# A change to a kernel

A Trainium2 kernel in raw Bass. Each change is traced through the code before it is run; then its result is given, and at the end why.

## The inputs

From the reference program:

~~~python
kernel_name = 'mk_perceiver_d2_seqx_r2_3ed189'
~~~

The reference program's inputs, by name, type and shape:

~~~text
x: float32 [8, 64, 512]
ctx_768: float32 [8, 1601, 384]
mask_BxS2_bk0: bool [8, 1601]
mask_BxS_bf1: bool [8, 64]
mask_BxS2_bf1: bool [8, 1601]
L0_xattn_ln_x_g: float32 [384]
L0_xattn_ln_x_b: float32 [384]
L0_xattn_ln_l_g: float32 [512]
L0_xattn_ln_l_b: float32 [512]
L0_xattn_qn_g: float32 [64]
L0_xattn_kn_g: float32 [64]
L0_xattn_Wq: float32 [512, 512]
L0_xattn_Wkv: float32 [1024, 384]
L0_xattn_Wlkv: float32 [1024, 512]
L0_xattn_Wo: float32 [512, 512]
L0_xattn_bo: float32 [512]
L0_attn_qkv_w: float32 [512, 1536]
L0_attn_qkv_b: float32 [1536]
L0_attn_out_w: float32 [512, 512]
L0_attn_out_b: float32 [512]
L0_ffn_Wg_s: float32 [1024, 512]
L0_ffn_Wu_s: float32 [1024, 512]
L0_ffn_Wd_s: float32 [512, 1024]
L0_ffn_Wg: float32 [8, 1024, 512]
L0_ffn_Wu: float32 [8, 1024, 512]
L0_ffn_Wd: float32 [8, 512, 1024]
L0_ffn_Wr: float32 [8, 512]
L0_ffn_rb: float32 [8]
L1_xattn_Wq: float32 [512, 128]
L1_xattn_Wk: float32 [384, 128]
L1_xattn_Wv: float32 [384, 512]
L1_xattn_W_film_in: float32 [512, 1024]
L1_xattn_b_film_in: float32 [1024]
L1_xattn_W_film_out: float32 [512, 1024]
L1_xattn_b_film_out: float32 [1024]
L1_xattn_g_norm_in: float32 [512]
L1_xattn_b_norm_in: float32 [512]
L1_xattn_g_norm_out: float32 [512]
L1_xattn_b_norm_out: float32 [512]
L1_xattn_g_ffn: float32 [512]
L1_xattn_b_ffn: float32 [512]
L1_xattn_W1: float32 [512, 2048]
L1_xattn_b1: float32 [2048]
L1_xattn_W2: float32 [2048, 512]
L1_xattn_b2: float32 [512]
L1_xattn_log_dt: float32 [512]
L1_xattn_A_re: float32 [512, 64]
L1_xattn_A_im: float32 [512, 64]
L1_xattn_C_re: float32 [512, 64]
L1_xattn_C_im: float32 [512, 64]
L1_xattn_D_skip: float32 [512]
L1_xattn_mod_gate: float32 []
L1_attn_wq: float32 [512, 512]
L1_attn_wk: float32 [512, 32]
L1_attn_wv: float32 [512, 32]
L1_attn_wo: float32 [512, 512]
L1_ffn_Wr: float32 [512, 8]
L1_ffn_W1: float32 [8, 512, 2048]
L1_ffn_W2: float32 [8, 2048, 512]
~~~

## The kernel

This version passes the check below. Parts that the changes do not touch are left out, as marked.

~~~python
from contextlib import ExitStack
import numpy as np
import concourse.bass as bass
from concourse import mybir
ALU = mybir.AluOpType
ACT = mybir.ActivationFunctionType
AXX = mybir.AxisListType.X
F32 = mybir.dt.float32
F32R = mybir.dt.float32r
BF16 = mybir.dt.bfloat16
U8 = mybir.dt.uint8
P = 128
NB, SEQ, D = 8, 64, 512
TOK = NB * SEQ
NT = TOK // P
KD = D // P
CTX, DC = 1601, 384
# ... lines 18 to 20 left out
CT = CFULL + 1
KEYS = CTX + SEQ
EPS = 1e-5
MASKED = -1e30
FIRST = 1
class Steps:
    def __init__(self, eng, sem, base=0):
        self.eng, self.sem, self.n, self.base = eng, sem, 0, base
    def did(self, ins):
        ins.then_inc(self.sem, 1)
        self.n += 1
    def wait(self):
        self.eng.wait_ge(self.sem, self.base + self.n)
# ... lines 34 to 37 left out
class Core:
    def __init__(self, nc, ctx, dram, out, debug):
        self.nc, self.dram, self.out, self.debug = nc, dram, out, debug
        self.ident = ctx.enter_context(nc.sbuf_tensor("ident", [P, P], F32))
        self.eps = ctx.enter_context(nc.sbuf_tensor("eps", [P, 1], F32))
        self.zero = ctx.enter_context(nc.sbuf_tensor("zero", [P, 1, 1], F32))
        self.kern = ctx.enter_context(nc.sbuf_tensor("kern", [P, KD, SEQ], F32))
# ... lines 45 to 49 left out
class Stage:
# ... lines 51 to 60 left out
    def sb(self, name, shape, dt=F32):
        return self.ctx.enter_context(self.nc.sbuf_tensor(f"{self.name}_{name}", shape, dt))
    def ps(self, name, shape, dt=F32):
        return self.ctx.enter_context(self.nc.psum_tensor(f"{self.name}_{name}", shape, dt))
    def sem(self, name):
        self.sems.append(self.nc.alloc_semaphore(f"{self.name}_{name}"))
        return self.sems[-1]
# ... lines 68 to 76 left out
class Norm:
# ... lines 78 to 84 left out
        self.own, self.inverted = s.sem(f"{name}_own"), s.sem(f"{name}_inverted")
    def on_vector(self, dve, src, dst, turn=0):
# ... lines 87 to 93 left out
        dve.reciprocal(self.rstd[:], self.rstd[:]).then_inc(self.inverted, 1)
# ... lines 95 to 108 left out
def transpose_tokens(pe, turned_psum, src, ident, ready, filled, drained=None, n=NT):
    pe.wait_ge(*ready)
    for t in range(n):
        if drained is not None and t >= 2:
            pe.wait_ge(drained, t - 1)
        for k in range(KD):
            last = pe.transpose(turned_psum[t % 2][:, k, :], src[:, t, k * P:(k + 1) * P], ident)
        last.then_inc(filled, 1)
def xattn0_queries(g, q_T, kl_T):
    nc, d = g.nc, g.dram
    with Stage(nc, "a1") as s:
# ... lines 120 to 131 left out
        turned = [s.ps(f"turned{i}", [P, KD, P]) for i in range(2)]
        proj = [s.ps(f"proj{i}", [P, D]) for i in range(2)]
        back = [s.ps(f"back{i}", [P, KD, P]) for i in range(2)]
# ... lines 135 to 150 left out
        def _(dve):
# ... lines 152 to 164 left out
            for n in range(2 * NT):
# ... lines 166 to 168 left out
                dve.tensor_reduce(ss[:, n % 2, :], sq[:, n % 2, :].rearrange("p (h c) -> p h c", h=8),
                                  AXX, ALU.add).then_inc(summed, 1)
# ... lines 171 to 174 left out
                if n < NT:
                    own.did(ins)
                    own.wait()
                    ins = dve.tensor_tensor(h, h, qk[:].unsqueeze(1).to_broadcast([P, 8, 64]), ALU.mult)
                ins.then_inc(heads_made, 1)
        def put_back(act, n):
# ... lines 181 to 183 left out
            act.activation(dst[:, :, t * P:(t + 1) * P], back[n % 2][:], ACT.Copy).then_inc(back_out, 1)
# ... lines 185 to 199 left out
        def _(pe):
            transpose_tokens(pe, turned, g.hn, g.ident[:], (norm.normed, 2 * NT), turned_full, turned_out)
            pe.wait_ge(turned_out, NT)
            for n in range(2 * NT + 1):
# ... lines 204 to 211 left out
                if n >= 1:
# ... lines 213 to 216 left out
                    for k in range(KD):
                        last = pe.transpose(back[m % 2][:, k, :], heads[:, m % 2, k * P:(k + 1) * P], g.ident[:])
                    last.then_inc(back_full, 1)
def xattn0_context(g, q_T, kl_T, latent_probs):
    nc, d = g.nc, g.dram
    PAIRS = 4
    PER_RING = CT * 2 + PAIRS * 4
# ... lines 224 to 228 left out
    with Stage(nc, "a2") as s:
# ... lines 230 to 250 left out
        total = s.sb("total", [P, 2])
        inv = s.sb("inv", [P, 2])
        probs_T = s.sb("probs_T", [P, CT, D])
        mixed = s.sb("mixed", [P, KC, D])
        wk = mixed
        ring = [s.ps(f"ring{i}", [P, 4, P]) for i in range(3)]
        ks = [s.ps(f"ks{i}", [P, D]) for i in range(2)]
        mix = [s.ps(f"mix{i}", [P, D]) for i in range(KC)]
# ... lines 259 to 264 left out
        ring_full, ring_out = s.sem("ring_full"), s.sem("ring_out")
# ... lines 266 to 271 left out
        row_top, exped, probs_ready = s.sem("row_top"), s.sem("exped"), s.sem("probs_ready")
# ... lines 273 to 318 left out
        def _(pool):
# ... lines 320 to 327 left out
            with pool.Fori(0, NB // 2) as i:
                for par in range(2):
                    b = i * 2 + par
                    for n, (lo, hi) in enumerate(GROUPS):
# ... lines 332 to 338 left out
                        pool.tensor_tensor(part, part, gain[0:m].unsqueeze(1).to_broadcast([m, hi - lo, DC]),
                                           ALU.mult).then_inc(pool_own, 1)
                        pool.wait_ge(pool_own, b * PER + (n + 3))
                        pool.tensor_tensor(part, part, bias[0:m].unsqueeze(1).to_broadcast([m, hi - lo, DC]),
# ... lines 343 to 346 left out
                    pool.tensor_scalar(mask[:, 0:CTX], mask8[:, par, :], -MASKED, MASKED, ALU.mult,
# ... lines 348 to 355 left out
        def _(dve):
# ... lines 357 to 378 left out
            def normalise_group(own, b, par, n):
# ... lines 380 to 382 left out
                own.did(dve.reciprocal(rstd[0:m, lo:hi], rstd[0:m, lo:hi]))
# ... lines 384 to 388 left out
            def sum_squares(b, par, t):
                m, i = size(t), (par * CT + t) % 2
                dve.wait_ge(squared, b * CT + (t + 1))
                dve.tensor_reduce(ss[0:m, i, :], keys[0:m, i, :].rearrange("p (h c) -> p h c", h=8),
                                  AXX, ALU.add).then_inc(summed, 1)
# ... lines 394 to 401 left out
            def take_scores(own, b, par, pair, c):
# ... lines 403 to 406 left out
                dve.tensor_tensor_reduce(out=probs[:, pair % 2, lo:hi], in0=ks[(par * PER_KS + n) % 2][:, 0:hi - lo],
                                         in1=mask[:, lo:hi], scale=1.0, scalar=-3e38, op0=ALU.add, op1=ALU.max,
                                         accum_out=top4[:, pair % 2, c:c + 1]).then_inc(ks_out, 1)
            def scale_probs(own, b, pair):
                dve.wait_ge(exped, b * PAIRS + (pair + 1))
                own.did(dve.reciprocal(inv[:, pair % 2:pair % 2 + 1], total[:, pair % 2:pair % 2 + 1]))
# ... lines 413 to 415 left out
            with dve.Fori(0, NB // 2) as i:
                for par in range(2):
# ... lines 418 to 433 left out
                    for pair in range(PAIRS):
# ... lines 435 to 439 left out
                        dve.tensor_reduce(neg_top[:, pair % 2:pair % 2 + 1], top4[:, pair % 2, :], AXX, ALU.max,
# ... lines 441 to 444 left out
        def _(act):
# ... lines 446 to 449 left out
            act.activation(wk_high[:], wk[:], ACT.Copy).then_inc(wk_high_ready, 1)
            def put_context(b, par, t):
# ... lines 452 to 457 left out
                act.activation(xn_T[:, (par * CT + t) % 2, :, 0:m], ring[(par * PER_RING + n) % 3][:, 0:KC, 0:m],
                               ACT.Copy).then_inc(ring_out, 1)
                if t % 2 == 0:
                    act.wait_ge(ring_out, b * PER_RING + (n + 1 + 3))
                    act.activation(xn_high[:, (par * CT + t) % 2, :, 0:m], xn_T[:, (par * CT + t) % 2, :, 0:m],
                                   ACT.Copy).then_inc(high_ready, 1)
# ... lines 464 to 480 left out
            def put_keys(b, par, t):
                m, n = size(t), turn(t, 1)
                act.wait_ge(ring_full, b * PER_RING + (n + 1) + FIRST)
                act.activation(k_T[:, :, t * P:t * P + m], ring[(par * PER_RING + n) % 3][:, :, 0:m],
                               ACT.Copy).then_inc(ring_out, 1)
            def exponentials(b, pair):
                act.wait_ge(row_top, b * PAIRS + (pair + 1))
                act.activation(probs[:, pair % 2, :], probs[:, pair % 2, :], ACT.Exp,
                               bias=neg_top[:, pair % 2:pair % 2 + 1],
                               accum_out=total[:, pair % 2:pair % 2 + 1]).then_inc(exped, 1)
            def put_probs(b, par, pair):
                for q in range(4):
                    n = 2 * CT + pair * 4 + q
                    bank = ring[(par * PER_RING + n) % 3]
                    act.wait_ge(ring_full, b * PER_RING + (n + 1) + FIRST)
                    cols = slice(pair * P, (pair + 1) * P)
                    if q < 3:
                        act.activation(probs_T[:, 4 * q:4 * q + 4, cols], bank[:], ACT.Copy).then_inc(ring_out, 1)
                    else:
                        act.activation(probs_T[0:CLAST, CFULL, cols], bank[0:CLAST, 0, :], ACT.Copy)
                        act.activation(latent_probs[:, bass.ds(b, 1), cols], bank[0:SEQ, 1, :].unsqueeze(1),
                                       ACT.Copy).then_inc(ring_out, 1)
            def put_mixed(b):
                act.wait_ge(mix_stored, b * (16 * KC) + FIRST)
                for f in range(KC):
                    act.wait_ge(mix_full, b * KC + (f + 1))
                    act.activation(mixed[:, f, :], mix[f][:], ACT.Copy).then_inc(mix_out, 1)
# ... lines 508 to 531 left out
        def _(pe):
# ... lines 533 to 535 left out
            def turn_context(b, par, t):
# ... lines 537 to 540 left out
                for k in range(KC):
                    last = pe.transpose(ring[(par * PER_RING + n) % 3][:, k, 0:m], xn[0:m, par, t, k * P:(k + 1) * P],
                                        g.ident[0:m, 0:m])
# ... lines 544 to 552 left out
            def turn_keys(b, par, t):
# ... lines 554 to 556 left out
                for k in range(4):
                    last = pe.transpose(ring[(par * PER_RING + n) % 3][:, k, 0:m],
                                        keys[0:m, (par * CT + t) % 2, k * P:(k + 1) * P], g.ident[0:m, 0:m])
                last.then_inc(ring_full, 1)
            def scores(b, par, pair):
# ... lines 562 to 566 left out
            def turn_probs(b, par, pair):
                pe.wait_ge(probs_ready, b * PAIRS + (pair + 1))
                for q in range(4):
                    n = 2 * CT + pair * 4 + q
                    bank = ring[(par * PER_RING + n) % 3]
                    pe.wait_ge(ring_out, b * PER_RING + (n + 1))
                    if q < 3:
                        for j in range(4):
                            t = 4 * q + j
                            last = pe.transpose(bank[:, j, :], probs[:, pair % 2, t * P:(t + 1) * P], g.ident[:])
                    else:
                        pe.transpose(bank[0:CLAST, 0, :], probs[:, pair % 2, CFULL * P:CTX], g.ident[:])
                        last = pe.transpose(bank[0:SEQ, 1, :], probs[:, pair % 2, CTX:KEYS], g.ident[:])
                    last.then_inc(ring_full, 1)
            with pe.Fori(0, NB // 2) as i:
                for par in range(2):
# ... lines 583 to 592 left out
                    scores(b, par, 0)
                    for pair in range(PAIRS):
                        if pair + 1 < PAIRS:
                            scores(b, par, pair + 1)
                        turn_probs(b, par, pair)
                    pe.wait_ge(ring_out, b * PER_RING + (PER_RING + 3))
                    for f in range(KC):
                        pe.wait_ge(mix_out, b * KC + FIRST)
                        for t in range(CT):
                            m = size(t)
                            last = pe.matmul(mix[f][:], xn[0:m, par, t, f * P:(f + 1) * P], probs_T[0:m, t, :],
                                             start=(t == 0), stop=(t == CT - 1))
                        last.then_inc(mix_full, 1)
def xattn0_output(g, latent_probs):
    nc, d = g.nc, g.dram
    with Stage(nc, "a3") as s:
# ... lines 609 to 614 left out
        o_T = s.sb("o_T", [P, 4, TOK])
        proj = [s.ps(f"proj{i}", [P, D]) for i in range(2)]
        heads = [s.ps(f"heads{i}", [P, TOK]) for i in range(2)]
# ... lines 618 to 630 left out
        def _(pool):
            pool.wait_ge(w_in, 64)
            pool.tensor_tensor(g.x[:], g.x[:], bo[:].unsqueeze(1).to_broadcast([P, NT, D]),
                               ALU.add).then_inc(biased, 1)
        @block.tensor
        def _(pe):
# ... lines 637 to 661 left out
            for t in range(NT):
                if t >= 2:
                    pe.wait_ge(y_out, t - 1)
                for k in range(KD):
                    last = pe.matmul(proj[t % 2][:], o_T[:, k, t * P:(t + 1) * P], wo[:, k, :],
# ... lines 667 to 669 left out
        def _(act):
            for b in range(NB):
                act.wait_ge(v_full, b + 1)
                act.activation(lat_v[:, b, :], proj[b % 2][0:SEQ, :], ACT.Copy).then_inc(v_out, 1)
            for pair in range(4):
                act.wait_ge(heads_full, pair + 1)
                act.activation(o_T[:, pair, :], heads[pair % 2][:], ACT.Copy).then_inc(heads_out, 1)
        @block.vector
        def _(dve):
            dve.wait_ge(biased, 1)
            for t in range(NT):
                dve.wait_ge(y_full, t + 1)
                dve.tensor_tensor(g.x[:, t, :], proj[t % 2][:], g.x[:, t, :], ALU.add).then_inc(y_out, 1)
def causal_attention(g, name, w_dram, n_k, rope, v_dram, v_cols, wo_dram, bias_dram, scale):
    nc, d = g.nc, g.dram
    H, HD = 16, 32
    NQK = 4 + n_k
    NPROJ = NQK * (2 if rope else 1)
    with Stage(nc, name) as s:
        w = s.sb("w", [P, KD, NPROJ * P])
# ... lines 690 to 702 stand in the diff
            cos = s.sb("cos", [P, TOK])
            sin = s.sb("sin", [P, TOK])
        else:
# ... lines 706 to 718 stand in the diff
        dve_own = s.sem("dve_own")
        block = s.block()
# ... lines 721 to 727 stand in the diff
            sp.dma_start(w[:], d[w_dram]).then_inc(w_in, 16)
            sp.dma_start(wv[:], d[v_dram]).then_inc(w_in, 16)
            sp.dma_start(wo[:], d[wo_dram]).then_inc(w_in, 16)
            if rope:
                sp.dma_start(cos[:], d["rope_cos"]).then_inc(w_in, 16)
                sp.dma_start(sin[:], d["rope_sin"]).then_inc(w_in, 16)
            else:
# ... lines 735 to 750 stand in the diff
                                   ALU.add).then_inc(biased, 1)
        @block.vector
        def _(dve):
            own = Steps(dve, dve_own)
            norm.on_vector(dve, g.x, g.hn)
            dve.wait_ge(w_in, W_IN)
            if rope:
                for n in range(NQK):
                    u = R_PROJ + 2 * n
                    dve.wait_ge(ring_full, u + 1)
                    own.did(dve.tensor_tensor(qk_T[:, n, :], flat(ring[u % 4]), cos[:], ALU.mult))
                    own.wait()
                    dve.sem_inc(ring_out, 1)
                    dve.wait_ge(ring_full, u + 2)
                    own.did(dve.tensor_tensor(half[:], flat(ring[(u + 1) % 4]), sin[:], ALU.mult))
                    own.wait()
                    dve.sem_inc(ring_out, 1)
                    dve.tensor_tensor(qk_T[:, n, :], qk_T[:, n, :], half[:], ALU.add).then_inc(heads_ready, 1)
                    dve.wait_ge(heads_ready, n + 1)
            else:
                for n in range(NQK):
                    u = R_PROJ + n
                    dve.wait_ge(ring_full, u + 1)
                    own.did(dve.tensor_scalar(qk_T[:, n, :], flat(ring[u % 4]), bias[:, n:n + 1], None, ALU.add))
                    own.wait()
                    dve.sem_inc(ring_out, 1)
            for t in range(NT):
                u = R_V + t
                dve.wait_ge(ring_full, u + 1)
                part = flat(ring[u % 4])[:, 0:v_cols]
                if rope:
                    own.did(dve.tensor_copy(v[:, t, :], part))
                else:
                    own.did(dve.tensor_tensor(v[:, t, :], part, bias_v[:], ALU.add))
# ... lines 785 to 811 stand in the diff
                dve.wait_ge(ring_full, R_Y + t + 1)
                dve.tensor_tensor(g.x[:, t, :], flat(ring[(R_Y + t) % 4]), g.x[:, t, :], ALU.add).then_inc(x_out, 1)
        @block.scalar
        def _(act):
            norm.on_scalar(act, g.eps[:])
# ... lines 817 to 832 stand in the diff
        def _(pe):
            pe.wait_ge(norm.normed, NT)
            for t in range(NT):
                for k in range(KD):
                    last = pe.transpose(ring[t][:, k, :], g.hn[:, t, k * P:(k + 1) * P], g.ident[:])
                last.then_inc(ring_full, 1)
            pe.wait_ge(w_in, W_IN)
            for n in range(NPROJ):
                u = R_PROJ + n
                pe.wait_ge(ring_out, max(u - 3, NT))
                col = (n // 2 + n % 2 * NQK) if rope else n
                for k in range(KD):
                    last = pe.matmul(flat(ring[u % 4]), w[:, k, col * P:(col + 1) * P], g.hT[:, k, :],
                                     start=(k == 0), stop=(k == KD - 1))
                last.then_inc(ring_full, 1)
            for t in range(NT):
                u = R_V + t
                pe.wait_ge(ring_out, u - 3)
                for k in range(KD):
                    last = pe.matmul(flat(ring[u % 4])[:, 0:v_cols], g.hT[:, k, t * P:(t + 1) * P], wv[:, k, :],
                                     start=(k == 0), stop=(k == KD - 1))
                last.then_inc(ring_full, 1)
            pe.wait_ge(ring_out, R_TILE)
# ... lines 856 to 889 stand in the diff
                u = R_Y + t
                for k in range(KD):
                    last = pe.matmul(flat(ring[u % 4]), o_T[:, k, t * P:(t + 1) * P], wo[:, k, :],
                                     start=(k == 0), stop=(k == KD - 1))
                last.then_inc(ring_full, 1)
def flat(bank):
    return bank[:].rearrange("p k n -> p (k n)")
E_N = 8
TOP = 2
def choose(dve, own, probs, above, equal, before, rank, chosen):
    mine = probs[:].unsqueeze(3).to_broadcast([P, NT, E_N, E_N])
    other = probs[:].unsqueeze(2).to_broadcast([P, NT, E_N, E_N])
    own.did(dve.tensor_tensor(above[:], other, mine, ALU.is_gt))
    own.did(dve.tensor_tensor(equal[:], other, mine, ALU.is_equal))
    own.wait()
    flat_equal = equal[:].rearrange("p t e f -> p t (e f)")
    own.did(dve.tensor_tensor(flat_equal, flat_equal, before[:].unsqueeze(1).to_broadcast([P, NT, E_N * E_N]),
# ... lines 907 to 910 left out
    own.did(dve.tensor_reduce(rank[:], above[:], AXX, ALU.add))
# ... lines 912 to 916 left out
def shared_and_routed_experts(g):
# ... lines 918 to 925 left out
    with Stage(nc, "c") as s:
# ... lines 927 to 931 left out
        before = s.sb("before", [P, E_N * E_N])
# ... lines 933 to 944 left out
        up = [s.ps(f"up{i}", [P, TOK]) for i in range(4)]
        y = [s.ps(f"y{i}", [P, D]) for i in range(NT)]
# ... lines 947 to 993 left out
        def _(dve):
# ... lines 995 to 1004 left out
            for t in range(NT):
                dve.wait_ge(h_high_ready, t + 1)
                r = slice(t * P, (t + 1) * P)
# ... lines 1008 to 1010 left out
            dve.tensor_tensor(probs[:], up[3][:, 0:NT * E_N].rearrange("p (t e) -> p t e", t=NT),
                              bias[:].unsqueeze(1).to_broadcast([P, NT, E_N]), ALU.add).then_inc(biased, 1)
# ... lines 1013 to 1036 left out
        def _(act):
            norm.on_scalar(act, g.eps[:])
            for t in range(NT):
                act.wait_ge(turned_full, t + 1)
                act.activation(g.hT[:, :, t * P:(t + 1) * P], y[t][:].rearrange("p (k n) -> p k n", k=KD),
                               ACT.Copy).then_inc(turned_out, 1)
            for t in range(NT):
                act.wait_ge(turned_out, t + 1)
                act.activation(h_high[:, :, t * P:(t + 1) * P], g.hT[:, :, t * P:(t + 1) * P],
                               ACT.Copy).then_inc(h_high_ready, 1)
            def split(e, m):
                act.wait_ge(w_in[m % LANDING], e * (16 * FC // LANDING) + (m // LANDING + 1) * 16)
                act.wait_ge(down_done, nth(e, m, BEGIN - SPLIT)) if not (isinstance(e, int) and e == 0) else None
                act.activation(w_high[:, m % SPLIT], arrived[:, m % LANDING], ACT.Copy).then_inc(high_ready, 1)
# ... lines 1051 to 1055 left out
            def gate(e, m, more):
# ... lines 1057 to 1064 left out
                act.activation(hidden_high[:, i, :], hidden[:, i, :], ACT.Copy).then_inc(hidden_high_ready, 1)
            in_chunks(act, gate, lambda e: None, lambda: ss.waves_on_scalar(act))
        @block.tensor
        def _(pe):
            pe.sem_inc(down_done, BEGIN)
            pe.wait_ge(norm.normed, NT)
            for t in range(NT):
                for k in range(KD):
                    last = pe.transpose(y[t][:, k * P:(k + 1) * P], g.hn[:, t, k * P:(k + 1) * P], g.ident[:])
# ... lines 1074 to 1082 left out
            def wide(e, m):
# ... lines 1084 to 1086 left out
                for part, bank, signal in ((GATE, up[i], gate_full), (UP, up[2 + i], up_full)):
                    for k in range(KD):
                        r = slice(k * P, (k + 1) * P)
                        last = product(pe, bank[:], (w_high[:, m % SPLIT, part, r], w_low[:, m % SPLIT, part, r]),
                                       (h_high[:, k, :], h_low[:, k, :]), k, KD - 1)
                    last.then_inc(signal, 1)
            def down(e, m):
# ... lines 1094 to 1097 left out
                for t in range(NT):
                    r = slice(t * P, (t + 1) * P)
# ... lines 1100 to 1108 left out
def capacity_experts(g):
# ... lines 1110 to 1116 left out
    with Stage(nc, "f") as s:
# ... lines 1118 to 1120 left out
        before = s.sb("before", [P, E_N * E_N])
        slots = s.sb("slots", [P, CAP])
        earlier = s.sb("earlier", [P, NT, TOK])
# ... lines 1124 to 1143 left out
        acc = [s.ps(f"acc{t}", [P, D]) for t in range(NT)]
        ring = [s.ps(f"ring{i}", [P, 512]) for i in range(2)]
        side = [s.ps(f"side{i}", [P, 512]) for i in range(2)]
# ... lines 1147 to 1150 left out
        exped, gates_ready, rows_full, rows_out = (s.sem("exped"), s.sem("gates_ready"), s.sem("rows_full"),
# ... lines 1152 to 1154 left out
        ring_full, ring_out = s.sem("ring_full"), s.sem("ring_out")
# ... lines 1156 to 1174 left out
        def _(pool):
# ... lines 1176 to 1183 left out
            pool.affine_select(out=earlier[:], in_=earlier[:], compare_op=ALU.is_gt, fill=0.0, base=0,
                               pattern=[[P, NT], [-1, TOK]], channel_multiplier=1).then_inc(pool_own, 1)
        @block.vector
        def _(dve):
# ... lines 1188 to 1195 left out
            own.did(dve.tensor_reduce(stat[:], logits, AXX, ALU.max))
            own.wait()
            dve.tensor_tensor(probs[:], logits, stat[:].unsqueeze(2).to_broadcast([P, NT, E_N]),
                              ALU.subtract).then_inc(centred, 1)
            dve.wait_ge(exped, 1)
            own.did(dve.tensor_reduce(stat[:], probs[:], AXX, ALU.add))
            own.wait()
            own.did(dve.reciprocal(stat[:], stat[:]))
            own.wait()
            own.did(dve.tensor_tensor(probs[:], probs[:], stat[:].unsqueeze(2).to_broadcast([P, NT, E_N]), ALU.mult))
# ... lines 1206 to 1254 left out
        def _(act):
# ... lines 1256 to 1258 left out
            for t in range(NT):
                act.wait_ge(turned_full, t + 1)
                act.activation(g.hT[:, :, t * P:(t + 1) * P], acc[t][:].rearrange("p (k n) -> p k n", k=KD),
                               ACT.Copy).then_inc(turned_out, 1)
            act.wait_ge(centred, 1)
            act.activation(probs[:], probs[:], ACT.Exp).then_inc(exped, 1)
            act.wait_ge(pool_own, 5)
            for e in range(E_N):
                act.wait_ge(rows_full, e + 1)
                act.activation(gate_rows[:, e, :], acc[e % NT][:], ACT.Copy).then_inc(rows_out, 1)
            with act.Fori(0, E_N) as e:
                for n, (lo, hi) in enumerate(TRIPLES):
                    act.wait_ge(ring_full, e * N_RING + (n + 1))
                    act.activation(hidden[:, lo:hi, :], ring[n % 2][:, 0:(hi - lo) * CAP]
                                   .rearrange("p (m n) -> p m n", m=hi - lo), ACT.Relu).then_inc(ring_out, 1)
                for j, (lo, hi) in enumerate(((0, 3), (3, 4))):
                    n = len(TRIPLES) + j
                    act.wait_ge(ring_full, e * N_RING + (n + 1))
                    act.activation(y_T[:, lo:hi, :], ring[n % 2][:, 0:(hi - lo) * CAP]
                                   .rearrange("p (m n) -> p m n", m=hi - lo), ACT.Copy).then_inc(ring_out, 1)
        @block.tensor
        def _(pe):
# ... lines 1281 to 1283 left out
            for t in range(NT):
                for k in range(KD):
                    last = pe.transpose(acc[t][:, k * P:(k + 1) * P], g.hn[:, t, k * P:(k + 1) * P], g.ident[:])
# ... lines 1287 to 1295 left out
            for e in range(E_N):
                if e >= NT:
                    pe.wait_ge(rows_out, e - NT + 1)
                for t in range(NT):
                    last = pe.transpose(acc[e % NT][:, t * P:(t + 1) * P], gate[:, t, e:e + 1].to_broadcast([P, P]),
                                        g.ident[:])
# ... lines 1302 to 1306 left out
            with pe.Fori(0, E_N) as e:
# ... lines 1308 to 1317 left out
                for j in range(2):
                    m = P if j == 0 else REST
                    pe.wait_ge(side_out, e * N_SIDE + (1 + j) + FIRST)
                    for t in range(NT):
                        last = pe.transpose(side[j][0:m, t * P:(t + 1) * P], pick_gate[:, t, j * P:j * P + m],
                                            g.ident[:])
# ... lines 1324 to 1326 left out
                for n, (lo, hi) in enumerate(TRIPLES):
                    pe.wait_ge(ring_out, e * N_RING + (n - 1 if n >= 2 else 0) + FIRST)
                    for m in range(lo, hi):
                        for k in range(KD):
                            last = pe.matmul(ring[n % 2][:, (m - lo) * CAP:(m - lo + 1) * CAP],
# ... lines 1332 to 1335 left out
                for j, (lo, hi) in enumerate(((0, 3), (3, 4))):
                    n = len(TRIPLES) + j
                    pe.wait_ge(ring_out, e * N_RING + len(TRIPLES) + FIRST)
                    for m in range(lo, hi):
                        for k in range(FC):
                            last = pe.matmul(ring[n % 2][:, (m - lo) * CAP:(m - lo + 1) * CAP],
# ... lines 1342 to 1345 left out
                for j in range(2):
                    m = P if j == 0 else REST
                    pe.wait_ge(side_out, e * N_SIDE + (3 + j) + FIRST)
                    for k in range(KD):
                        last = pe.transpose(side[j][0:m, k * P:(k + 1) * P], y_T[:, k, j * P:j * P + m], g.ident[:])
# ... lines 1351 to 1362 left out
class StateSpace:
# ... lines 1364 to 1374 left out
        self.loaded, self.own = s.sem("ss_loaded"), s.sem("ss_own")
# ... lines 1376 to 1384 left out
    def steps_on_scalar(self, act):
        act.wait_ge(self.loaded, 96)
        act.activation(self.dt[:], self.dt[:], ACT.Exp).then_inc(self.dt_ready, 1)
    def waves_on_scalar(self, act):
        v = self.v
        act.wait_ge(self.phased, 1)
        act.activation(v["er"][:], v["ar"][:], ACT.Exp).then_inc(self.waved, 1)
        act.activation(v["rs"][:], v["rs"][:], ACT.Sin).then_inc(self.waved, 1)
        act.activation(v["rc"][:], v["rc"][:], ACT.Sin).then_inc(self.waved, 1)
    def on_vector(self, dve):
        dve.wait_ge(self.inverse_in, 1)
        dve.reciprocal(self.v["t2"][:], self.v["t2"][:]).then_inc(self.inverse_out, 1)
    def on_gpsimd(self, pool):
        v, inp, own = self.v, self.inp, Steps(pool, self.own)
# ... lines 1399 to 1407 left out
        dt = self.dt[:].unsqueeze(2).to_broadcast([P, KD, S4])
# ... lines 1409 to 1447 left out
        for c in range(KD):
            one = [P, 1, S4]
            wr, wi = v["wr"][:, c:c + 1, :], v["wi"][:, c:c + 1, :]
            tt(re[:, 0:1, :], v["rs"][:, c:c + 1, :], self.g.zero[:].to_broadcast(one), ALU.add)
            tt(im[:, 0:1, :], v["rc"][:, c:c + 1, :], self.g.zero[:].to_broadcast(one), ALU.add)
            h = 1
            while h < SEQ:
                br, bi = wr.to_broadcast([P, h, S4]), wi.to_broadcast([P, h, S4])
# ... lines 1456 to 1475 left out
def xattn1_context(g, c_T):
    nc, d = g.nc, g.dram
    HD, HEADS, ROUNDS = 32, 4, 4
# ... lines 1479 to 1481 left out
    BUFS = 3
# ... lines 1483 to 1485 left out
    with Stage(nc, "d2") as s:
# ... lines 1487 to 1498 left out
        scores = s.sb("scores", [P, 2 * BUFS, CTX])
# ... lines 1500 to 1503 left out
        total = s.sb("total", [P, 2 * BUFS])
        share = s.sb("share", [P, 2, SEQ])
        mean_T = s.sb("mean_T", [P, CT, SEQ])
        ring = [s.ps(f"ring{i}", [P, 4, P]) for i in range(2)]
# ... lines 1508 to 1515 left out
        ring_full, ring_out = s.sem("ring_full"), s.sem("ring_out")
        ks_full, ks_out = s.sem("ks_full"), s.sem("ks_out")
        picked, exped, probs_ready, share_ready = (s.sem("picked"), s.sem("exped"), s.sem("probs_ready"),
# ... lines 1519 to 1545 left out
        def _(pool):
# ... lines 1547 to 1550 left out
            pool.tensor_tensor(stack[:], g.ident[:, 0:SEQ], g.ident[:, SEQ:P], ALU.add).then_inc(pool_own, 1)
# ... lines 1552 to 1567 left out
            def step(b, par, turn, last):
                for r in range(2):
                    if r == 1 and not last:
                        prepare(b + 2, (par + 2) % BUFS, turn + (par + 2) // BUFS)
                    pool.wait_ge(exped, b * 2 + (r + 1))
# ... lines 1573 to 1579 left out
        def _(dve):
# ... lines 1581 to 1599 left out
            def shares(b, par):
                own = Steps(dve, dve_own, 2)
                dve.wait_ge(exped, b * 2 + 2)
# ... lines 1603 to 1648 left out
        def _(act):
# ... lines 1650 to 1652 left out
            for t in range(NT):
                act.wait_ge(ring_full, t + 1)
                act.activation(g.hT[:, :, t * P:(t + 1) * P], ring[t % 2][:], ACT.Copy).then_inc(ring_out, 1)
            act.wait_ge(q_full, 1)
            act.activation(q_T[:], ks[0][:], ACT.Copy).then_inc(q_out, 1)
# ... lines 1658 to 1660 left out
            def put_context(b, tiles):
                for t in tiles:
# ... lines 1663 to 1666 left out
                    act.activation(context_T[:, t // 4 % 2, :, t % 4 * P:t % 4 * P + m], ring[t % 2][:, 0:KC, 0:m],
                                   ACT.Copy).then_inc(ring_out, 1)
# ... lines 1669 to 1672 left out
            def put_keys(b, c):
                lo, hi = CHUNKS[c]
                act.wait_ge(ks_full, b * PER_KS + (c + 1))
                act.activation(k_T[:, lo:hi], ks[c % 3][:, 0:hi - lo], ACT.Copy).then_inc(ks_out, 1)
            def put_scores(b, par):
                for n in range(8):
# ... lines 1679 to 1681 left out
                    act.activation(scores[:, 2 * par + r, lo:hi], ks[(4 + n) % 3][:, 0:hi - lo],
                                   ACT.Copy).then_inc(ks_out, 1)
            def exponentials(b, par, r):
# ... lines 1685 to 1687 left out
                act.activation(neg_top[:, i:i + 1], best[:, i, 0:1], ACT.Copy, scale=-SCALE).then_inc(act_own, 1)
                act.wait_ge(act_own, 1)
                top = neg_top[:, i:i + 1]
                act.activation(best_exp[:], best[:, i, :], ACT.Exp, bias=top, scale=SCALE,
                               accum_out=total[:, i:i + 1]).then_inc(act_own, 1)
                act.activation(scores[:, i, :], scores[:, i, :], ACT.Exp, bias=top, scale=SCALE).then_inc(act_own, 1)
                act.activation(left[:, r, :], left[:, r, :], ACT.Exp, bias=top, scale=SCALE).then_inc(act_own, 1)
                act.wait_ge(act_own, 4)
                act.sem_inc(exped, 1)
            def step(b, par, turn, last):
# ... lines 1698 to 1702 left out
                for j in range(2):
                    act.wait_ge(mean_full, b * 2 + (j + 1) + FIRST)
                    if j == 0:
                        act.activation(mean_T[:, 0:8, :], mean[0][:], ACT.Copy).then_inc(mean_out, 1)
                    else:
                        act.activation(mean_T[:, 8:CFULL, :], mean[1][:, 0:CFULL - 8, :],
                                       ACT.Copy).then_inc(mean_out, 1)
                        act.activation(mean_T[0:CLAST, CFULL, :], mean[1][0:CLAST, CFULL - 8, :],
                                       ACT.Copy).then_inc(mean_out, 1)
# ... lines 1712 to 1714 left out
                act.activation(c_T[:, :, bass.ds(b * SEQ, SEQ)], mix[:], ACT.Copy).then_inc(mix_out, 1)
# ... lines 1716 to 1798 left out
def film_and_mlp(g, c_T):
# ... lines 1800 to 1802 left out
    with Stage(nc, "d3") as s:
# ... lines 1804 to 1824 left out
        ring = [s.ps(f"ring{i}", [P, TOK]) for i in range(4)]
# ... lines 1826 to 1830 left out
        masked, gates_ready = s.sem("masked"), s.sem("gates_ready")
        ring_full, ring_out = s.sem("ring_full"), s.sem("ring_out")
# ... lines 1833 to 1858 left out
        def _(dve):
            own = Steps(dve, own_dve)
            dve.wait_ge(v_in, V_IN)
            for k in range(KC):
                dve.tensor_tensor(c_T[:, k, :], c_T[:, k, :], mask8[:], ALU.mult).then_inc(masked, 1)
# ... lines 1864 to 1932 left out
        def _(act):
            norm.on_scalar(act, g.eps[:])
            for m in range(KD):
                act.wait_ge(ring_full, m + 1)
                act.activation(value_T[:, m, :], ring[m % 4][:], ACT.Copy).then_inc(ring_out, 1)
            act.wait_ge(gates_ready, 2)
            for n in range(2 * KD):
                bias = vecs["b_film_in" if n < KD else "b_film_out"]
                if n == KD + BY_TENSOR:
                    for i in range((KD - BY_TENSOR) * SEQ):
# ... lines 1943 to 1945 left out
                        act.activation(diag[:, i % 4, :], g.ident[:], ACT.Copy,
                                       scale=g.kern[:, k, l:l + 1]).then_inc(diag_ready, 1)
                if n >= 2:
                    act.wait_ge(film_used, n - 1)
                for j in range(2):
                    u = R_IN + 2 * n + j
                    act.wait_ge(ring_full, u + 1)
                    act.activation(film[:, n % 2, j, :], ring[u % 4][:], ACT.Identity,
                                   bias=bias[:, j * KD + n % KD:j * KD + n % KD + 1],
                                   scale=vecs["mod_gate"][:, 0:1]).then_inc(ring_out, 1)
# ... lines 1956 to 1963 left out
        def _(pe):
            pe.wait_ge(w_v_in, 16)
            pe.wait_ge(masked, KC)
# ... lines 1967 to 2052 left out
def load_x(g):
    nc = g.nc
    with Stage(nc, "i") as s:
# ... lines 2056 to 2062 left out
        def _(pool):
# ... lines 2064 to 2067 left out
            pool.memset(g.ident[:], 0.0).then_inc(cleared, 1)
# ... lines 2069 to 2106 left out
def layout(inputs):
# ... lines 2108 to 2154 left out
    cols = []
# ... lines 2156 to 2177 left out
~~~

## The check

Each version is built for the chip and then run in the instruction-level simulator with its race detector on. The run must end, and the outputs must be finite and agree with the reference within bounds. A version can fail by a data race, a semaphore race, a deadlock, NaN or inf, wrong values, a read of memory that it has not written, or a refusal by the build. The simulator fills memory that was never written with NaN and refuses most reads of bytes that still belong to an earlier tile.

## Change 1, to the kernel above

~~~diff
--- before.py
+++ after.py
@@ -690,13 +690,15 @@
         wv = s.sb("wv", [P, KD, v_cols])
         wo = s.sb("wo", [P, KD, D])
         norm = Norm(s)
-        causal = s.sb("causal", [P, P])
+        square = s.sb("square", [P, P])
+        causal = s.sb("causal", [P, SEQ])
         qk_T = s.sb("qk_T", [P, NQK, TOK])
         v = s.sb("v", [P, NT, v_cols])
-        scores = s.sb("scores", [P, 4, 4, P])
-        top = s.sb("top", [P, H])
-        total = s.sb("total", [P, H])
-        probs_T = s.sb("probs_T", [P, H, P])
+        v_swapped = s.sb("v_swapped", [P, NT, v_cols])
+        scores = s.sb("scores", [P, 2, H, SEQ])
+        top = s.sb("top", [P, 2, H])
+        total = s.sb("total", [P, 2, H])
+        probs_T = s.sb("probs_T", [P, 2, 8, P])
         o_T = s.sb("o_T", [P, 4, TOK])
         if rope:
             half = s.sb("half", [P, TOK])
@@ -706,13 +708,13 @@
             bias = s.sb("bias", [P, NQK])
             bias_v = s.sb("bias_v", [P, v_cols])
             bias_o = s.sb("bias_o", [P, D])
-        bank = [s.ps(f"bank{i}", [P, 4, P]) for i in range(4)]
+        bank = [s.ps(f"bank{i}", [P, 8, SEQ]) for i in range(4)]
         ring = [s.ps(f"ring{i}", [P, 4, P]) for i in range(4)]
         w_in = s.sem("w_in")
         mask_made = s.sem("mask_made")
         ring_full, ring_out = s.sem("ring_full"), s.sem("ring_out")
         heads_ready = s.sem("heads_ready")
-        v_ready = s.sem("v_ready")
+        v_ready, v_moved = s.sem("v_ready"), s.sem("v_moved")
         scores_full, masked, centred = s.sem("scores_full"), s.sem("masked"), s.sem("centred")
         exped, probs_ready, probs_turned = s.sem("exped"), s.sem("probs_ready"), s.sem("probs_turned")
         o_full, o_out, biased, x_out = s.sem("o_full"), s.sem("o_out"), s.sem("biased"), s.sem("x_out")
@@ -721,7 +723,7 @@
         R_PROJ = NT
         R_V = R_PROJ + NPROJ
         R_TILE = R_V + NT
-        R_Y = R_TILE + 5 * NT
+        R_Y = R_TILE + 3 * NT
         W_IN = 16 * (5 if rope else 6)
         @block.sync
         def _(sp):
@@ -735,16 +737,20 @@
                 sp.dma_start(bias[:], d[bias_dram + "_qk"]).then_inc(w_in, 16)
                 sp.dma_start(bias_v[:], rows(d[bias_dram + "_v"])).then_inc(w_in, 16)
                 sp.dma_start(bias_o[:], rows(d[bias_dram + "_o"])).then_inc(w_in, 16)
+            sp.wait_ge(v_ready, 1)
+            sp.dma_start(v_swapped[0:SEQ, :, :], v[SEQ:P, :, :]).then_inc(v_moved, 16)
+            sp.dma_start(v_swapped[SEQ:P, :, :], v[0:SEQ, :, :]).then_inc(v_moved, 16)
         @block.gpsimd
         def _(pool):
-            pool.memset(causal[:], 0.0).then_inc(mask_made, 1)
+            pool.memset(square[:], 0.0).then_inc(mask_made, 1)
             pool.wait_ge(mask_made, 1)
-            pool.affine_select(out=causal[:], in_=causal[:], compare_op=ALU.is_ge, fill=MASKED, base=0,
+            pool.affine_select(out=square[:], in_=square[:], compare_op=ALU.is_ge, fill=MASKED, base=0,
                                pattern=[[-1, P]], channel_multiplier=1).then_inc(mask_made, 1)
             pool.wait_ge(mask_made, 2)
-            pool.memset(causal[SEQ:P, 0:SEQ], MASKED).then_inc(mask_made, 1)
+            pool.tensor_copy(causal[0:SEQ, :], square[0:SEQ, 0:SEQ]).then_inc(mask_made, 1)
+            pool.tensor_copy(causal[SEQ:P, :], square[SEQ:P, SEQ:P]).then_inc(mask_made, 1)
             if not rope:
-                pool.wait_ge(mask_made, 3)
+                pool.wait_ge(mask_made, 4)
                 pool.wait_ge(norm.normed, NT)
                 pool.wait_ge(w_in, W_IN)
                 pool.tensor_tensor(g.x[:], g.x[:], bias_o[:].unsqueeze(1).to_broadcast([P, NT, D]),
@@ -785,27 +791,34 @@
                 own.wait()
                 dve.sem_inc(ring_out, 1)
             dve.sem_inc(v_ready, 1)
-            dve.wait_ge(mask_made, 3)
-            for t in range(NT):
-                if t >= 1:
-                    dve.wait_ge(ring_full, R_TILE + 5 * (t - 1) + 4)
-                for i in range(4):
-                    dve.wait_ge(scores_full, 4 * t + i + 1)
-                    dve.tensor_tensor(scores[:, i, :, :], bank[i][:], causal[:].unsqueeze(1).to_broadcast([P, 4, P]),
-                                      ALU.add).then_inc(masked, 1)
-                dve.wait_ge(masked, 4 * t + 4)
-                by_head = scores[:].rearrange("p i c k -> p (i c) k")
-                own.did(dve.tensor_reduce(top[:], by_head, AXX, ALU.max))
+            dve.wait_ge(mask_made, 4)
+            def centre(t):
+                if t >= 2:
+                    dve.wait_ge(ring_full, R_TILE + 3 * (t - 2) + 2)
+                for j in range(2):
+                    dve.wait_ge(scores_full, 2 * t + j + 1)
+                    dve.tensor_tensor(scores[:, t % 2, 8 * j:8 * j + 8, :], bank[t % 2 * 2 + j][:],
+                                      causal[:].unsqueeze(1).to_broadcast([P, 8, SEQ]), ALU.add).then_inc(masked, 1)
+                dve.wait_ge(masked, 2 * t + 2)
+                own.did(dve.tensor_reduce(top[:, t % 2, :], scores[:, t % 2, :, :], AXX, ALU.max))
                 own.wait()
-                dve.tensor_tensor(by_head, by_head, top[:].unsqueeze(2).to_broadcast([P, H, P]),
+                dve.tensor_tensor(scores[:, t % 2, :, :], scores[:, t % 2, :, :],
+                                  top[:, t % 2, :].unsqueeze(2).to_broadcast([P, H, SEQ]),
                                   ALU.subtract).then_inc(centred, 1)
+            def divide(t):
                 dve.wait_ge(exped, t + 1)
-                own.did(dve.tensor_reduce(total[:], by_head, AXX, ALU.add))
+                own.did(dve.tensor_reduce(total[:, t % 2, :], scores[:, t % 2, :, :], AXX, ALU.add))
                 own.wait()
-                own.did(dve.reciprocal(total[:], total[:]))
+                own.did(dve.reciprocal(total[:, t % 2, :], total[:, t % 2, :]))
                 own.wait()
-                dve.tensor_tensor(by_head, by_head, total[:].unsqueeze(2).to_broadcast([P, H, P]),
+                dve.tensor_tensor(scores[:, t % 2, :, :], scores[:, t % 2, :, :],
+                                  total[:, t % 2, :].unsqueeze(2).to_broadcast([P, H, SEQ]),
                                   ALU.mult).then_inc(probs_ready, 1)
+            centre(0)
+            for t in range(NT):
+                if t + 1 < NT:
+                    centre(t + 1)
+                divide(t)
             if not rope:
                 dve.wait_ge(biased, 1)
             for t in range(NT):
@@ -817,16 +830,22 @@
             for t in range(NT):
                 act.wait_ge(ring_full, t + 1)
                 act.activation(g.hT[:, :, t * P:(t + 1) * P], ring[t % 4][:], ACT.Copy).then_inc(ring_out, 1)
-            for t in range(NT):
+            def exponentiate(t):
                 act.wait_ge(centred, t + 1)
-                act.activation(scores[:], scores[:], ACT.Exp, scale=scale).then_inc(exped, 1)
-                if t >= 1:
-                    act.wait_ge(ring_full, R_TILE + 5 * t)
-                for i in range(4):
-                    u = R_TILE + 5 * t + i
+                act.activation(scores[:, t % 2, :, :], scores[:, t % 2, :, :], ACT.Exp,
+                               scale=scale).then_inc(exped, 1)
+            exponentiate(0)
+            for t in range(NT):
+                if t + 1 < NT:
+                    exponentiate(t + 1)
+                if t >= 2:
+                    act.wait_ge(ring_full, R_TILE + 3 * (t - 2) + 3)
+                for j in range(2):
+                    u = R_TILE + 3 * t + j
                     act.wait_ge(ring_full, u + 1)
-                    act.activation(probs_T[:, 4 * i:4 * i + 4, :], ring[u % 4][:], ACT.Copy).then_inc(ring_out, 1)
-                u = R_TILE + 5 * t + 4
+                    act.activation(probs_T[:, t % 2, 4 * j:4 * j + 4, :], ring[u % 4][:],
+                                   ACT.Copy).then_inc(ring_out, 1)
+                u = R_TILE + 3 * t + 2
                 act.wait_ge(ring_full, u + 1)
                 act.activation(o_T[:, :, t * P:(t + 1) * P], ring[u % 4][:], ACT.Copy).then_inc(ring_out, 1)
         @block.tensor
@@ -856,34 +875,47 @@
             if rope:
                 pe.wait_ge(heads_ready, NQK)
             def tile_scores(t):
-                tok = slice(t * P, (t + 1) * P)
-                for i in range(4):
-                    if t >= 1:
-                        pe.wait_ge(masked, 4 * (t - 1) + i + 1)
-                    r = slice(HD * i, HD * i + HD)
+                for j in range(2):
+                    if t >= 2:
+                        pe.wait_ge(masked, 2 * (t - 2) + j + 1)
                     for c in range(4):
                         key = 4 + (c if n_k == 4 else 0)
-                        last = pe.matmul(bank[i][:, c, :], qk_T[r, c, tok], qk_T[r, key, tok], start=True, stop=True)
+                        for i in (2 * j, 2 * j + 1):
+                            r = slice(HD * i, HD * i + HD)
+                            for b in range(2):
+                                rows_b = slice(b * SEQ, b * SEQ + SEQ)
+                                tok = slice(t * P + b * SEQ, t * P + b * SEQ + SEQ)
+                                last = pe.matmul(bank[t % 2 * 2 + j][rows_b, i % 2 * 4 + c, :], qk_T[r, c, tok],
+                                                 qk_T[r, key, tok], start=True, stop=True)
                     last.then_inc(scores_full, 1)
             tile_scores(0)
-            for t in range(NT):
-                if t + 1 < NT:
-                    tile_scores(t + 1)
+            tile_scores(1)
+            for t in range(NT):
                 pe.wait_ge(probs_ready, t + 1)
-                for i in range(4):
-                    u = R_TILE + 5 * t + i
+                for j in range(2):
+                    u = R_TILE + 3 * t + j
                     pe.wait_ge(ring_out, u - 3)
-                    for c in range(4):
-                        last = pe.transpose(ring[u % 4][:, c, :], scores[:, i, c, :], g.ident[:])
+                    for m in range(4):
+                        pair = scores[:, t % 2, 8 * j + 2 * m:8 * j + 2 * m + 2, :]
+                        last = pe.transpose(ring[u % 4][:, m, :], pair.rearrange("p h k -> p (h k)"), g.ident[:])
                     last.then_inc(ring_full, 1)
-                u = R_TILE + 5 * t + 4
+                if t + 2 < NT:
+                    tile_scores(t + 2)
+                u = R_TILE + 3 * t + 2
                 pe.wait_ge(ring_out, u)
+                if t == 0:
+                    pe.wait_ge(v_moved, 32)
                 for c in range(4):
+                    at = slice(c % 2 * SEQ, c % 2 * SEQ + SEQ)
                     for i in range(4):
                         h = c * 4 + i
-                        vh = v[:, t, h * HD:(h + 1) * HD] if v_cols > HD else v[:, t, :]
-                        last = pe.matmul(ring[u % 4][i * HD:(i + 1) * HD, c, :], vh, probs_T[:, i * 4 + c, :],
-                                         start=True, stop=True)
+                        cols = slice(h * HD, (h + 1) * HD) if v_cols > HD else slice(0, HD)
+                        for b in range(2):
+                            values = v if c % 2 == b else v_swapped
+                            last = pe.matmul(ring[u % 4][i * HD:(i + 1) * HD, c, b * SEQ:b * SEQ + SEQ],
+                                             values[at, t, cols],
+                                             probs_T[at, t % 2, 2 * i + c // 2, b * SEQ:b * SEQ + SEQ],
+                                             start=True, stop=True)
                 last.then_inc(ring_full, 1)
             pe.wait_ge(ring_out, R_Y)
             for t in range(NT):
~~~

### Trace

1. Hunks, in order.
- Buffers: `square` [P,P], `causal` [P,64], `v_swapped`, `scores` [P,2,16,64], `top`/`total` [P,2,16], `probs_T` [P,2,8,128].
- PSUM `bank{i}` becomes [P,8,64] fp32; new semaphore `v_moved`.
- `R_Y = R_TILE + 3 * NT`.
- Sync: two SBUF-to-SBUF DMAs from `v` into `v_swapped`, after `v_ready`.
- Pool: mask built in `square`, two copies into `causal`; `mask_made` reaches 4.
- Vector: `centre`/`divide`, double-buffered on t % 2.
- Scalar: `exponentiate` one tile ahead; two `probs_T` copies and one `o_T` copy per tile.
- Tensor: `tile_scores` writes two head rows per bank; paired transposes; output matmuls alternate `v` and `v_swapped`.

2. Space. Each `bank` is 8·64·4 = 2048 bytes, one bank; four of them and four `ring` make 8 banks as before. `scores` stays 8192 bytes and `probs_T` stays 8192 bytes. `v_swapped` adds at most 4·512·4 = 8192 bytes; the stage total cannot be formed from the printed lines.

3. Mask. Increments: memset 1, `affine_select` 2, two copies 3 and 4. The copies follow `pool.wait_ge(mask_made, 2)` and write disjoint partitions 0:64 and 64:128. Both readers wait for 4, which needs both copies. `square[64+p, 64+k]` is kept where p ≥ k, so the lower half is a causal triangle too. All of `causal` is written before the first read.

4. `v_swapped`. `dve.sem_inc(v_ready, 1)` follows `own.wait()` on the last `v` write, so the DMAs read finished data. `pe.wait_ge(v_moved, 32)` at t == 0 is the full count of both DMAs, ahead of every read. The two destinations together cover 128 partitions.

5. Ring counts. Uses per tile: u = R_TILE+3t, +1 (transposes), +2 (output). With NT = 4 the last is R_TILE+11, and R_Y = R_TILE+12 agrees. `pe.wait_ge(ring_out, u - 3)` frees slot u % 4 from use u−4. `pe.wait_ge(ring_out, u)` before the output matmuls covers both `probs_T` copies of tile t.

6. Can the streams deadlock? Vector order: centre 0, centre 1, divide 0, centre 2, divide 1, centre 3, divide 2, divide 3. Tensor order: scores 0, scores 1, transposes 0 (needs `probs_ready` 1 from divide 0, which needs `exped` 1, available), scores 2 (needs `masked` 1 and 2), output 0. Scalar at t = 1 runs `exponentiate(2)` first, which needs centre 2. Centre 2 needs `ring_full` ≥ R_TILE+2 and `scores_full` 5 and 6, all issued before output 0. Centre 3 needs `ring_full` R_TILE+5 and `scores_full` 8, issued in tensor trip 1 before output 1, whose wait needs scalar's copies of t = 1; those come before `exponentiate(3)`. No cycle forms.

7. Buffer reuse. `scores[:, 0]` is rewritten by centre 2 after `ring_full` R_TILE+2, which is the second transpose group of tile 0. `probs_T[:, 0]` is rewritten at t = 2 after `ring_full` R_TILE+3, the output matmuls of tile 0. `bank[0]` is rewritten by scores 2, j = 0, after `masked` 1, its reader. `top` and `total` halves are reused two tiles later, after waits on `exped` and `ring_full` that follow their last readers. Each reuse has its wait.

8. Indices. Bank j holds slot `i % 2 * 4 + c`, so the head slot in `scores` is 8j + (i%2)·4 + c = 4i + c. Transpose m of group j takes slots 8j+2m and 8j+2m+1 and lands at `probs_T` index 4j+m. For slot 4i+c the index is 2i + c//2, partition half c % 2, matching `probs_T[at, t % 2, 2 * i + c // 2, ...]`. For c%2 = 0, b = 1, `v_swapped[0:64]` holds `v[64:128]`, batch 1's values. The arithmetic is right, and every matmul has `start=True`, so none accumulates.

9. Do two TensorE row tiles now write one bank? The Trainium skill, "TensorE: Matmul & The Clock Gate", states that the row tile comes from the operands' start partition and the column tile from the output's start partition, and that matmuls in distinct row groups run concurrently. The old code wrote `bank[i][:, c, :]` with `r = slice(HD * i, ...)`, one row tile per bank. New code, t = 0, j = 0, c = 0:
- i = 0, b = 0: operands on partitions 0:32, output `bank[0][0:64, 0, :]`.
- i = 0, b = 1: row tile 0, `bank[0][64:128, 0, :]`.
- i = 1, b = 0: operands on partitions 32:64, output `bank[0][0:64, 4, :]`.
- i = 1, b = 1: row tile 32, `bank[0][64:128, 4, :]`.
Row tiles 0 and 32 write `bank[0]` on the same quadrants 0–1, two instructions apart. The only wait in `tile_scores` is `pe.wait_ge(masked, ...)` under `if t >= 2`, outside the c and i loops, and only `last` increments a semaphore. The Trainium skill, "PSUM — Partial Sum Buffer", states that different row tiles must not access the same bank at once, that software has to synchronise them, and that such writes into one bank × quadrant raise the collision error at four or more columns. These write 64 columns. Program-order start and end of matmuls does not stop their overlap. No line separates them, so this is an unordered bank conflict in `tile_scores(0)`, and again for j = 1 with row tiles 64 and 96 in `bank[1]`.

10. Output matmuls. Previously K was 128, a single row tile. Now `at` is 0:64 for even c and 64:128 for odd c, all into `ring[u % 4]`. For c = 0, i = 0 the output is partitions 0:32 from row tile 0; for c = 1, i = 0 it is partitions 0:32 from row tile 64, eight matmuls later with no wait. This is a second conflict of the same kind, met after the first.

11. Legality. Operand starts are 0, 32, 64, 96 and output starts are 0, 32, 64, 96, within the tile rule. `pair` is 128 contiguous fp32 columns. Pool touches only SBUF; vector reads one PSUM input with `causal` starting at partition 0.

12. Weighing. Counts, indices and cross-engine waits close. The same-bank writes from different row tiles occur on every schedule, first in `tile_scores(0)` on `bank[0]`, then in the output matmuls. The forecast is a failure by PSUM bank conflict, with some chance that the detector treats the TensorE queue as ordered.

Verdict before the run: it fails with a data race (chance of passing: 22 in 100).

### Result

The version failed with a data race.

~~~text
PsumBankConflict: PSUM bank conflict (core 0): PE WRITE(b_bank0) and the earlier PE WRITE(b_bank0) both use PSUM bank 0, partitions 0-31, and nothing orders them: the earlier instruction is PE instruction #2833 and engine PE is only synchronized with PE instructions through #2832. PSUM collision: two Tensor Engine matmuls from different row tiles (stationary operands at SBUF partitions 0 and 32, tiling mode 32x64) write the same PSUM bank quadrant (partitions 0-63 and 0-63) without ordering. The PE array runs different row tiles of one tiling mode concurrently; on trn2 this is NRT error 1004 (PSUM_COLLISION) at 4 or more fp32 columns per matmul and silently wrong sums at 1-2 columns.
Prior Instruction I-4510 :  PE Matmult wait:S[b_ring_out]>=16 out=[dt.float32@b_bank0_set:[[512, 64], [1, 64]]] in=[dt.float32@b_qk_T_set+2048:[[4096, 32], [1, 64]], dt.float32@b_qk_T_set:[[4096, 32], [1, 64]]] start_tensor_calc=True stop_tensor_calc=True tile_size=(32, 64) tile_position=(0, 0) 
Current Instruction I-4512 :  PE Matmult out=[dt.float32@b_bank0_set+256:[[512, 64], [1, 64]]] in=[dt.float32@b_qk_T_set+133120:[[4096, 32], [1, 64]], dt.float32@b_qk_T_set+131072:[[4096, 32], [1, 64]]] start_tensor_calc=True stop_tensor_calc=True tile_size=(32, 64) tile_position=(32, 0) 
~~~

## Trying a fix

Step 9 found this fault: instructions I-4510 and I-4512 are its i = 0 and i = 1 matmuls with b = 0 into `b_bank0`, from row tiles 0 and 32. Step 10 names the same slip in `ring[u % 4]`. Both places need a TensorE completion wait between row tiles, with matmuls grouped by row tile.

~~~diff
--- before.py
+++ after.py
@@ -716,4 +716,5 @@
         heads_ready = s.sem("heads_ready")
         v_ready, v_moved = s.sem("v_ready"), s.sem("v_moved")
+        pe_own = s.sem("pe_own")
         scores_full, masked, centred = s.sem("scores_full"), s.sem("masked"), s.sem("centred")
         exped, probs_ready, probs_turned = s.sem("exped"), s.sem("probs_ready"), s.sem("probs_turned")
@@ -875,12 +876,16 @@
             if rope:
                 pe.wait_ge(heads_ready, NQK)
+            own = Steps(pe, pe_own)
             def tile_scores(t):
                 for j in range(2):
                     if t >= 2:
                         pe.wait_ge(masked, 2 * (t - 2) + j + 1)
-                    for c in range(4):
-                        key = 4 + (c if n_k == 4 else 0)
-                        for i in (2 * j, 2 * j + 1):
-                            r = slice(HD * i, HD * i + HD)
+                    for i in (2 * j, 2 * j + 1):
+                        if i % 2 == 1:
+                            own.did(last)
+                            own.wait()
+                        r = slice(HD * i, HD * i + HD)
+                        for c in range(4):
+                            key = 4 + (c if n_k == 4 else 0)
                             for b in range(2):
                                 rows_b = slice(b * SEQ, b * SEQ + SEQ)
@@ -906,5 +911,8 @@
                 if t == 0:
                     pe.wait_ge(v_moved, 32)
-                for c in range(4):
+                for c in (0, 2, 1, 3):
+                    if c == 1:
+                        own.did(last)
+                        own.wait()
                     at = slice(c % 2 * SEQ, c % 2 * SEQ + SEQ)
                     for i in range(4):
~~~

Each bank now takes all matmuls of one row tile, then a wait on the last one's completion, then those of the other. The same holds for even and odd c in the output. Matmuls complete in order, so one increment covers its group, and TensorE waits only on work already issued, which adds no deadlock. Output addresses do not depend on loop order. The risks are one more semaphore and a fault that the early stop hid; the counts and indices traced above make that unlikely. Chance of passing: 87 in 100.

The patched version passed the check.

The run confirms that the waits order the row tiles in both places, though no run tested the `ring` hunk alone; the patched version was not run on a chip. The patch cures the fault and keeps the change's layout and double buffering. It gives up overlap between row tiles within a bank: i = 2j with i = 2j + 1, and even c with odd c. The printed lines show no other place to mend.

## Why change 1 failed

The rule is in the message and in the Trainium skill, "PSUM — Partial Sum Buffer": different row tiles of one tiling mode may not write one bank × quadrant at once, and software must order them. Before the change, `bank[i][:, c, :]` gave each bank one row tile, and the output matmuls had one row tile in all.

A chip would show the fault too: at 64 columns, above the threshold of four, the skill page reports error 1004.

The trace in hindsight. Step 9 decided it, with its list of row tiles per bank. One detail is false, without effect on the verdict: step 3 speaks of "Both readers", but only vector's `centre` reads `causal`; the pool's wait for `mask_made` 4 precedes an add on `g.x` that does not read it. Step 12's doubt, that the detector might treat the TensorE queue as ordered, is settled: it does not across row tiles of one tiling mode on one bank × quadrant. Step 10's conflict was never reached unguarded; the patched version puts a wait there. Step 2 left the stage total unformed; the build accepted the space.

To carry over. When a change repacks matmuls with fewer than 128 contraction rows into PSUM, list for each bank the start partitions of the operands that write it; two row tiles of one tiling mode on one bank × quadrant need separate banks or quadrants, or a wait or an explicit drain between them.
